# A change to a kernel

A Trainium2 kernel in Tile. Each change is traced through the code before it is run; then its result is given, and at the end why.

## The inputs

From the reference program:

~~~python
kernel_name = 'mk_conv_seq_d2_conv_nchw128_9ff37a'
~~~

The reference program's inputs, by name, type and shape:

~~~text
x: float32 [16, 128, 56, 56]
L0_conv_pos_w: float32 [128, 1, 3, 3]
L0_conv_pos_b: float32 [128]
L0_conv_ln1_g: float32 [128]
L0_conv_ln1_b: float32 [128]
L0_conv_qkv_w: float32 [128, 384]
L0_conv_qkv_b: float32 [384]
L0_conv_lepe_w: float32 [128, 1, 5, 5]
L0_conv_lepe_b: float32 [128]
L0_conv_wo_w: float32 [128, 128]
L0_conv_wo_b: float32 [128]
L0_conv_ln2_g: float32 [128]
L0_conv_ln2_b: float32 [128]
L0_conv_mlp_w1: float32 [128, 384]
L0_conv_mlp_b1: float32 [384]
L0_conv_mlp_w2: float32 [384, 128]
L0_conv_mlp_b2: float32 [128]
L1_conv_conv_w: float32 [128, 128, 3, 3]
L1_conv_conv_b: float32 [128]
L1_conv_gn_w: float32 [128]
L1_conv_gn_b: float32 [128]
L1_conv_in_proj_w: float32 [64, 16]
L1_conv_conv1d_w: float32 [32, 1, 4]
L1_conv_conv1d_b: float32 [32]
L1_conv_x_proj_w: float32 [33, 32]
L1_conv_dt_proj_w: float32 [32, 1]
L1_conv_dt_proj_b: float32 [32]
L1_conv_A_log: float32 [32, 16]
L1_conv_D: float32 [32]
L1_conv_out_proj_w: float32 [16, 32]
~~~

## The kernel

This version passes the check below. Parts that the changes do not touch are left out, as marked.

~~~python
from contextlib import ExitStack
from functools import partial
import numpy as np
import concourse.bass as bass
import concourse.tile as tile
from concourse import mybir
from concourse._compat import with_exitstack
F32 = mybir.dt.float32
U32 = mybir.dt.uint32
AF = mybir.ActivationFunctionType
ALU = mybir.AluOpType
AX = mybir.AxisListType
PSUM = bass.MemoryType.PSUM
P = 128
H = W = 56
HW = H * W
WIN = 7
NW = WIN * WIN
WP = 64
BLK = 448
NBLK = HW // BLK
HEADS = 4
HD = 32
TOPK = 4
HID = 384
SCALE = P ** -0.5
LN_EPS = 1e-6
GN_EPS = 1e-5
EXP_LN = "natural_log_exp_and_others"
SILU = "silu_and_others"
_PERM = np.concatenate([np.arange(0, P, 2), np.arange(1, P, 2)])
def _vectors(cols):
    return np.ascontiguousarray(np.stack(cols, axis=1))
# ... lines 34 to 47 left out
def _layer0_constants():
    mean = np.full((P, P), 1.0 / P, np.float32)
    return {"k_ident": np.eye(P, dtype=np.float32), "k_mean": mean, "k_centre": np.eye(P, dtype=np.float32) - mean}
_J, _L4, _D8 = np.arange(P) // 32, np.arange(P) // 8 % 4, np.arange(P) % 8
_D = 8 * _J + _D8
# ... lines 53 to 114 left out
def _load(nc, pool, ap, name):
    t = pool.tile(list(ap.shape), F32, tag=name, name=name)
    nc.sync.dma_start(t, ap)
    return t
def _act_set(tc, name):
    tc.keep_in_program_order(tc.nc.scalar.preload_act_table_set(name))
def _chain(tc, start):
    last = {}
    for i in tc.nc.cur_bb.bb.instructions[start:]:
        before = last.get(i.engine)
        if before is not None:
            tc.add_manual_dep(
                i, before, mybir.DependencyInfo(mybir.DependencyClass.NoSync, mybir.DependencyReason.DATA),
                reason="program order",
            )
        last[i.engine] = i.name
class Convolution:
    def __init__(self, nc, pool, t, x1):
        self.nc, self.t, self.x1, self.tails = nc, t, x1, {}
        self.pad = pool.tile([P, H + 2, W + 2], F32, tag="pad", name="pad")
        self.second = pool.tile([P, H + 2, W + 2], F32, tag="y", name="y")
        self.y = self.second.rearrange("c h w -> c (h w)")
        self.weights = pool.tile([P, 9, P], F32, tag="conv", name="conv")
        self.vec = pool.tile(list(t["b_vec"].shape), F32, tag="vec1", name="vec1")
        self.tails[0] = pool.tile([P, 64], F32, tag="tail0", name="tail_0")
    def bring(self):
        self.nc.sync.dma_start(self.weights, self.t["b_conv"])
        self.nc.sync.dma_start(self.vec, self.t["b_vec"])
    def load(self, b):
        self.nc.sync.dma_start(self.pad[:, 1 : H + 1, 1 : W + 1], self.x1[b].rearrange("c (h w) -> c h w", w=W))
    def taps(self, bank, i, taps):
        for k in taps:
            dy, dx = divmod(k, 3)
            self.nc.tensor.matmul(
                bank[:, 0:BLK], lhsT=self.weights[:, k, :],
                rhs=self.pad[:, 8 * i + dy : 8 * i + dy + 8, dx : dx + W], start=(k == 0), stop=(k == 8),
            )
    def keep(self, bank, b, i):
        y, tail, at, bias = self.y, self.tails[b], i * BLK, self.vec[:, 0:1]
        def put(dst, rows, src):
            self.nc.scalar.activation(dst[rows], bank[rows, src], AF.Identity, bias=bias[rows])
        lo, hi = slice(0, 64), slice(64, P)
        if i == NBLK - 1:
            put(y[:, at : HW - 64], lo, slice(0, BLK - 64))
            put(tail, lo, slice(BLK - 64, BLK))
        else:
            put(y[:, at : at + BLK], lo, slice(0, BLK))
        if i == 0:
            put(tail, hi, slice(0, 64))
            put(y[:, 0 : BLK - 64], hi, slice(64, BLK))
        else:
            put(y[:, at - 64 : at + BLK - 64], hi, slice(0, BLK))
@with_exitstack
def layer0(ctx: ExitStack, tc: tile.TileContext, x, t, x1, conv):
    nc = tc.nc
    NB = x.shape[0]
    AHEAD = 5
    OPS = [("begin", 0)] + [(kind, k) for k in range(1, 8) for kind in ("product", "sum")]
    xv = x.rearrange("b (c two) h w -> b two c h w", two=2)
    cst = ctx.enter_context(tc.tile_pool(name="l0c", bufs=1))
    w1 = ctx.enter_context(tc.tile_pool(name="l0w1", bufs=1))
    w2 = ctx.enter_context(tc.tile_pool(name="l0w2", bufs=2))
    w3 = ctx.enter_context(tc.tile_pool(name="l0w3", bufs=3))
    w6 = ctx.enter_context(tc.tile_pool(name="l0w6", bufs=AHEAD + 1))
    banks = ctx.enter_context(tc.tile_pool(name="l0p", bufs=1, space=PSUM))
    pads = (conv.pad, conv.second)
    for pad in pads:
        for edge in (pad[:, 0, :], pad[:, H + 1, :], pad[:, :, 0], pad[:, :, W + 1]):
            nc.gpsimd.memset(edge, 0.0)
    pos = _load(nc, cst, t["a_pos"], "pos")
    ident = _load(nc, cst, t["k_ident"], "ident0")
    for rows in (slice(0, 27), slice(27, H)):
        for two in range(2):
            nc.sync.dma_start(
                pads[0][64 * two : 64 * two + 64, 1 + rows.start : 1 + rows.stop, 1 : W + 1], xv[0, two][:, rows]
            )
    lep = _load(nc, cst, t["a_lepe"], "lep")
    vec = _load(nc, cst, t["a_vec"], "vec0")
    mean = _load(nc, cst, t["k_mean"], "mean")
    centre = _load(nc, cst, t["k_centre"], "centre")
    wqkv = _load(nc, cst, t["a_qkv"], "wqkv")
    wm1 = _load(nc, cst, t["a_w1"], "wm1")
    wo = _load(nc, cst, t["a_wo"], "wo0")
    wm2 = _load(nc, cst, t["a_w2"], "wm2")
    pos_b, ln1_g, ln1_b, lepe_b, wo_b, ln2_g, ln2_b, mlp_b2 = (vec[:, i : i + 1] for i in range(8))
    def bank(name):
        return banks.tile([P, 512], F32, tag=name, name=name)
    g0, ptt, pvt, po, *sums_ = (bank(k) for k in ("g0", "ptt", "pvt", "po", "lepe0", "lepe1"))
    ps = banks.tile([P, 2, 512], F32, tag="ps", name="ps")
    nc.vector.tensor_scalar_add(pos[:, 4:5], pos[:, 4:5], 1.0)
    diag = conv.weights
    for k in range(9):
        nc.vector.tensor_scalar_mul(diag[:, k, :], ident, pos[:, k : k + 1])
    eps = cst.tile([P, 1], F32, tag="eps0", name="eps0")
    nc.vector.memset(eps, LN_EPS)
    zero = cst.tile([P, 1], F32, tag="zero0", name="zero0")
    nc.vector.memset(zero, 0.0)
    vpads = [cst.tile([P, 12, W + 4], F32, tag=f"vpad{k}", name=f"vpad{k}") for k in range(3)]
    for v in vpads:
        nc.gpsimd.memset(v, 0.0)
    images = [{"b": b, "xh": {}, "y2": {}, "q": {}} for b in range(NB)]
    held = {}
    def load(b, two):
        nc.sync.dma_start(pads[b % 2][64 * two : 64 * two + 64, 1 : H + 1, 1 : W + 1], xv[b, two])
    def tap(im, i, k):
        dy, dx = divmod(k, 3)
        return pads[im["b"] % 2][:, 8 * i + dy : 8 * i + dy + 8, dx : dx + W]
    def fresh(im, i):
        pool = w3 if i in (0, 1, 2, NBLK - 1) else w2
        im["xh"][i] = pool.tile([P, BLK], F32, tag=f"xh{i}", name=f"xh_{im['b']}_{i}")
    def spread_taps(im, i, at, taps):
        if taps[0] == 0:
            fresh(im, i)
        for k in taps:
            nc.tensor.matmul(
                at[:, 0:BLK], lhsT=diag[:, k, :], rhs=tap(im, i, k), start=(k == 0), stop=(k == 8),
                skip_group_check=True,
            )
        if taps[-1] == 8:
            nc.scalar.activation(im["xh"][i], at[:, 0:BLK], AF.Identity, bias=pos_b)
    def begin(im, i, engine):
        fresh(im, i)
        out = im["xh"][i].rearrange("c (h w) -> c h w", w=W)
        engine.tensor_scalar(out, tap(im, i, 0), pos[:, 0:1], pos_b, ALU.mult, ALU.add)
    def position(im, i, taps):
        out = im["xh"][i].rearrange("c (h w) -> c h w", w=W)
        for k in taps:
            nc.vector.scalar_tensor_tensor(out, tap(im, i, k), pos[:, k : k + 1], out, ALU.mult, ALU.add)
    def beside(im, i, op):
        kind, k = OPS[op]
        if kind == "begin":
            begin(im, i, nc.gpsimd)
        elif kind == "product":
            held["tap"] = w1.tile([P, BLK], F32, tag="tap", name=f"tap_{im['b']}_{i}_{k}")
            out = held["tap"].rearrange("c (h w) -> c h w", w=W)
            nc.gpsimd.tensor_scalar(out, tap(im, i, k), pos[:, k : k + 1], zero, ALU.mult, ALU.add)
        else:
            nc.gpsimd.tensor_add(im["xh"][i], im["xh"][i], held["tap"])
    def centred(at, im, i):
        held["pc"] = at[:, 0:BLK]
        nc.tensor.matmul(held["pc"], lhsT=centre, rhs=im["xh"][i], start=True, stop=True)
    def squared(n):
        sq = held["sq"] = w1.tile([P, BLK], F32, tag="sq", name=f"sq_{n}")
        nc.scalar.activation(sq, held["pc"], AF.Square)
    def variance(at):
        held["pv"] = at[:, 0:BLK]
        nc.tensor.matmul(held["pv"], lhsT=mean, rhs=held["sq"], start=True, stop=True)
    def deviation(n):
        rstd = held["rstd"] = w1.tile([P, BLK], F32, tag="rstd", name=f"rstd_{n}")
        nc.scalar.activation(rstd, held["pv"], AF.Ln, bias=eps)
        nc.scalar.activation(rstd, rstd, AF.Exp, scale=-0.5)
    by_row = "c (r w x) -> c w r x"
    def windows(im, i):
        n = f"{im['b']}_{i}"
        y = held["y"] = w1.tile([P, BLK], F32, tag="y1", name=f"y1_{n}")
        nc.vector.tensor_mul(
            y.rearrange("c (w r x) -> c w r x", w=WIN, r=8),
            held["pc"].rearrange(by_row, r=8, w=WIN),
            held["rstd"].rearrange(by_row, r=8, w=WIN),
        )
        if i == 0:
            im["sum"] = w2.tile([P, NW], F32, tag="ysum", name=f"ysum_{n}")
            im["kv"] = w2.tile([P, NW, WP, 2], F32, tag="kv", name=f"kv_{n}")
        nc.vector.tensor_reduce(
            im["sum"][:, WIN * i : WIN * i + WIN], y.rearrange("c (w p) -> c w p", p=WP), AX.X, ALU.add
        )
    def project(at, s):
        held["pq", s] = at[:, 0:BLK]
        nc.tensor.matmul(at[:, 0:BLK], lhsT=wqkv[:, s, :], rhs=held["y"], start=True, stop=True)
    def keep(im, i, s):
        src = held["pq", s].rearrange("c (w p) -> c w p", p=WP)
        if s == 0:
            q = im["q"][i] = w1.tile([P, WIN, WP], F32, tag=f"q{i}", name=f"q_{im['b']}_{i}")
            nc.scalar.activation(q, src, AF.Identity, bias=bias[:, 0:1], scale=SCALE)
        else:
            kv = im["kv"][:, WIN * i : WIN * i + WIN, :, s - 1]
            nc.scalar.activation(kv, src, AF.Identity, bias=bias[:, s : s + 1])
    def sums(im):
        b = im["b"]
        for s in range(2):
            nc.tensor.matmul(g0[:, 64 * s : 64 * s + NW], lhsT=wqkv[:, s, :], rhs=im["sum"], start=True, stop=True)
        qs = held["qs"] = w1.tile([P, 2, NW], F32, tag="qs", name=f"qs_{b}")
        for s, scale in ((0, SCALE), (1, 1.0)):
            nc.scalar.activation(
                qs[:, s, :], g0[:, 64 * s : 64 * s + NW], AF.Identity, bias=bias64[:, s : s + 1], scale=scale
            )
    def route(im):
        b, qs = im["b"], held["qs"]
        out = g0[0:NW, 128 : 128 + NW]
        nc.tensor.matmul(out, lhsT=qs[:, 0, :], rhs=qs[:, 1, :], start=True, stop=True)
        logits = w1.tile([NW, NW], F32, tag="logits", name=f"logits_{b}")
        nc.vector.tensor_copy(logits, out)
        top = w1.tile([NW, 8], F32, tag="top", name=f"top_{b}")
        ix = im["ix"] = w2.tile([NW, 8], U32, tag="ix", name=f"ix_{b}")
        nc.vector.max(top, logits)
        nc.vector.max_index(ix, top, logits)
        nc.vector.tensor_scalar_min(ix, ix, NW - 1)
        line = im["line"] = w1.tile([1, NW, TOPK], U32, tag="line", name=f"line_{b}")
        nc.sync.dma_start(line, ix[:, 0:TOPK])
    def gather(im, w):
        sel = im["sel", w] = w6.tile([P, TOPK, WP, 2], F32, tag="sel", name=f"sel_{im['b']}_{w}")
        if w % 2 == 0:
            n = min(2, NW - w)
            _, im["at"] = nc.values_load_multi_w_load_instructions(
                im["line"][:, w : w + n, :].rearrange("o w j -> o (w j)"), engines=(mybir.EngineType.SP,),
                min_val=0, max_val=NW - 1, skip_runtime_bounds_check_because="the indices are at most 48",
            )
        vs = im["at"][TOPK * (w % 2) :]
        for j in range(TOPK):
            nc.sync.dma_start(
                sel[:, j, :, :].rearrange("c p s -> c (p s)"),
                im["kv"][:, bass.ds(vs[j], 1), :, :].rearrange("c o p s -> c (o p s)"),
            )
    def scores(im, w):
        q, sel = im["q"][w // WIN][:, w % WIN, :], im["sel", w]
        for h in range(HEADS):
            p, s = divmod(h, 2)
            rows = slice(HD * h, HD * h + HD)
            nc.tensor.matmul(
                ps[64 * s : 64 * s + 64, p, 0:256], lhsT=q[rows], rhs=sel[rows, :, :, 0].rearrange("c j p -> c (j p)"), start=True, stop=True
            )
    def largest(im, w):
        st = im["st", w] = w3.tile([P, 3, 2], F32, tag="sst", name=f"sst_{im['b']}_{w}")
        nc.vector.tensor_reduce(st[:, 0, :], ps[:, :, 0:256], AX.X, ALU.max, negate=True)
    def exponentials(im, w):
        st = im["st", w]
        im["e", w] = [w3.tile([P, 256], F32, tag=f"e{p}", name=f"e{p}_{im['b']}_{w}") for p in range(2)]
        for p, e in enumerate(im["e", w]):
            nc.scalar.activation(
                e, ps[:, p, 0:256], AF.Exp, bias=st[:, 0, p : p + 1], accum_out=st[:, 1, p : p + 1]
            )
    def inverse(im, w):
        st = im["st", w]
        nc.vector.reciprocal(st[:, 2, :], st[:, 1, :])
    def weights(im, w):
        for p, e in enumerate(im["e", w]):
            nc.gpsimd.tensor_scalar(e, e, im["st", w][:, 2, p : p + 1], zero, ALU.mult, ALU.add)
    def transpose_values(im, w):
        for k in range(w, w + (1 if w % WIN == WIN - 1 else 2)):
            sel = im["sel", k]
            for h in range(2):
                at = P * (2 * (k - w) + h)
                nc.tensor.transpose(
                    pvt[:, at : at + P], sel[:, 2 * h : 2 * h + 2, :, 1].rearrange("c j p -> c (j p)"), ident
                )
    def keep_values(im, w):
        v = w2.tile([P, 2, 2, P], F32, tag="v", name=f"v_{im['b']}_{w}")
        n = 1 if w % WIN == WIN - 1 else 2
        nc.scalar.copy(v[:, 0:n].rearrange("k n h c -> k (n h c)"), pvt[:, 0 : 2 * P * n])
        for k in range(n):
            im["v", w + k] = v[:, k]
    def transpose_weights(im, w):
        for p, e in enumerate(im["e", w]):
            for h in range(2):
                nc.tensor.transpose(
                    ptt[:, P * (2 * p + h) : P * (2 * p + h + 1)], e[:, h * P : (h + 1) * P], ident
                )
    def keep_weights(im, w):
        at = im["att", w] = w2.tile([P, 2, 2, P], F32, tag="att", name=f"att_{im['b']}_{w}")
        nc.scalar.copy(at.rearrange("k p h q -> k (p h q)"), ptt)
    def attend(im, w):
        at, v = im["att", w], im["v", w]
        out = po[:, (w % WIN) * WP : (w % WIN + 1) * WP]
        for h in range(2):
            for head in range(HEADS):
                p, s = divmod(head, 2)
                rows = slice(HD * head, HD * head + HD)
                nc.tensor.matmul(
                    out[rows], lhsT=v[:, h, rows], rhs=at[:, p, h, s * WP : (s + 1) * WP],
                    start=(h == 0), stop=(h == 1), skip_group_check=True,
                )
    def vpad(im, r):
        return vpads[(im["b"] * NBLK + r) % 3]
    def surround(im, r):
        v = vpad(im, r)
        def put(lines, i, rows):
            nc.gpsimd.tensor_copy(
                v[:, lines, 2 : W + 2].rearrange("c r (w x) -> c w r x", x=8),
                im["kv"][:, WIN * i : WIN * i + WIN, :, 1].rearrange("c w (r x) -> c w r x", x=8)[:, :, rows, :],
            )
        put(slice(2, 10), r, slice(0, 8))
        if r == 0:
            nc.gpsimd.memset(v[:, 0:2, :], 0.0)
        else:
            put(slice(0, 2), r - 1, slice(6, 8))
        if r == NBLK - 1:
            nc.gpsimd.memset(v[:, 10:12, :], 0.0)
        else:
            put(slice(10, 12), r + 1, slice(0, 2))
    def convolve(im, r, k):
        v = vpad(im, r)
        acc = sums_[(im["b"] * NBLK + r) % 2][:, 0:BLK].rearrange("c (h w) -> c h w", w=W)
        dy, dx = divmod(k, 5)
        src = v[:, dy : dy + 8, dx : dx + W]
        if k == 0:
            nc.vector.tensor_scalar(acc, src, lep[:, 0:1], lepe_b, ALU.mult, ALU.add)
            return
        out = acc
        if k == 24:
            lepe = im["lepe", r] = w2.tile([P, BLK], F32, tag="lepe", name=f"lepe_{im['b']}_{r}")
            out = lepe.rearrange("c (h w) -> c h w", w=W)
        nc.vector.scalar_tensor_tensor(out, src, lep[:, k : k + 1], acc, ALU.mult, ALU.add)
    def collect(im, r):
        o = held["o"] = w1.tile([P, BLK], F32, tag="o", name=f"o_{im['b']}_{r}")
        nc.vector.tensor_add(
            o.rearrange("c (r w x) -> c r w x", r=8, w=WIN),
            po[:, 0:BLK].rearrange("c (w r x) -> c r w x", w=WIN, r=8),
            im["lepe", r].rearrange("c (r w x) -> c r w x", r=8, w=WIN),
        )
    def project_out(at):
        held["pw"] = at[:, 0:BLK]
        nc.tensor.matmul(held["pw"], lhsT=wo, rhs=held["o"], start=True, stop=True)
    def residual(im, r):
        xh = im["xh"][r]
        nc.vector.scalar_tensor_tensor(xh, held["pw"], wo_b, xh, ALU.add, ALU.add)
    def second(im, r):
        y2 = im["y2"][r] = w1.tile([P, BLK], F32, tag=f"y2{r}", name=f"y2_{im['b']}_{r}")
        nc.vector.tensor_mul(y2, held["pc"], held["rstd"])
    hidden = (ps[:, 0, :], pvt, ptt)
    def expand(im, i, s):
        if s == 0:
            im["hid", i] = w2.tile([P, 3, BLK], F32, tag="hid", name=f"hid_{im['b']}_{i}")
        ph = hidden[s][:, 0:BLK]
        nc.tensor.matmul(ph, lhsT=wm1[:, s, :], rhs=im["y2"][i], start=True, stop=True)
        nc.scalar.activation(im["hid", i][:, s, :], ph, AF.Gelu, bias=bias[:, 3 + s : 4 + s])
    def contract(im, i, k):
        pm = (g0, po)[k % 2][:, 0:BLK]
        for s in range(3):
            nc.tensor.matmul(pm, lhsT=wm2[:, s, :], rhs=im["hid", i][:, s, :], start=(s == 0), stop=(s == 2))
        r = w3.tile([P, BLK], F32, tag="r", name=f"r_{im['b']}_{i}")
        nc.vector.scalar_tensor_tensor(r, pm, mlp_b2, im["xh"][i], ALU.add, ALU.add)
        nc.sync.dma_start(x1[im["b"]][:, i * BLK : (i + 1) * BLK], r)
    TAPS = (4, 2, 2, 3, 3, 3, 2)
    slot = [0]
    def convolve_on(count):
        for at in range(slot[0], slot[0] + count):
            r = at // 25
            r -= (r - at) % 2
            if 0 <= r < NB * NBLK:
                convolve(images[r // NBLK], r % NBLK, (at - 25 * r) // 2)
        slot[0] += count
    ROUND = NBLK * len(OPS)
    LEAD, FIRST = 41, 20
    ENDS = ((7, 15, 23, 30, 38, 45), (1, 5, 15, 26, 36, 45))
    begun = [ROUND]
    def beside_to(n, count):
        if n < NB:
            while begun[0] < n * ROUND + count:
                at = begun[0] % ROUND
                beside(images[begun[0] // ROUND], at // len(OPS), at % len(OPS))
                begun[0] += 1
    def open_step(im, t):
        scores(im, t)
        largest(im, t)
    def step(im, nxt, t):
        r, c = divmod(t, WIN)
        b = im["b"]
        n = f"{b}_{t}"
        out, row = (im, r - 1) if r else (images[b - 1], NBLK - 1)
        old, new = r > 0 or b > 0, nxt is not None
        if t + AHEAD < NW:
            gather(im, t + AHEAD)
        if t == 0 and early and not new:
            conv.load(0)
        if t in (20, 24) and b + 2 < NB:
            load(b + 2, t // 4 - 5)
        if c < 3 and new and r:
            keep(nxt, r - 1, c)
        if c == 2 and old:
            residual(out, row)
        if c == 3 and old:
            squared(n)
        if c == 4 and old:
            deviation(n)
        if c == 5 and new:
            squared(n)
        if c == 6 and new:
            deviation(n)
        if t > 0 or b == 0:
            open_step(im, t)
        if t > 1:
            attend(im, t - 2)
        if c == 1 and r:
            collect(im, r - 1)
        if c == 4 and old:
            second(out, row)
        if c == 6 and new:
            windows(nxt, r)
        convolve_on(TAPS[c] - 1)
        if new:
            ends, lead = (ENDS[1], LEAD) if b else (ENDS[0], FIRST)
            if t in ends:
                position(nxt, 1 + ends.index(t), (8,))
            if t < 45:
                beside_to(b + 1, lead + -(-(ROUND - lead) * (t + 1) // 45))
            else:
                beside_to(b + 2, 3 * (t - 44) // 2)
        exponentials(im, t)
        inverse(im, t)
        if t in (1, 8, 17, 27):
            surround(im, 3 + (1, 8, 17, 27).index(t))
        if t in (36, 44) and new:
            surround(nxt, (t - 36) // 8)
        weights(im, t)
        if c == 1 and new and r:
            project(g0, 2)
        waits = c in (1, 4, 6)
        if not waits:
            piece(im, nxt, out, row, c, r)
        if t > 0:
            transpose_weights(im, t - 1)
            keep_weights(im, t - 1)
        if c % 2 == 0:
            transpose_values(im, t)
            keep_values(im, t)
        convolve_on(1)
        if waits:
            piece(im, nxt, out, row, c, r)
    def piece(im, nxt, out, row, c, r):
        old, new = r > 0 or im["b"] > 0, nxt is not None
        if c == 0 and new and r:
            project(g0, 1)
        if c == 1 and old:
            project_out(pvt)
        if early and not new:
            first(r if c > 4 else r - 1, {5: (0, 1, 2), 6: (3, 4), 0: (5, 6, 7), 1: (8,)}.get(c, ()))
        if c == 2 and old:
            centred(g0, out, row)
        if c == 3 and old:
            variance(pvt)
        if c == 4 and new:
            centred(g0, nxt, r)
        if c == 5 and new:
            variance(pvt)
        if c == 6 and new:
            project(g0, 0)
    early = NB > 2
    def first(i, taps):
        if i >= 0 and taps:
            conv.taps(g0, i, taps)
            if taps[-1] == 8:
                conv.keep(g0, 0, i)
    def mlp(im, nxt):
        b, last = im["b"], NBLK - 1
        blocks = [(images[b - 1], last)] if b else []
        blocks += [(im, i) for i in range(last)]
        far = images[b + 2] if b + 2 < NB else None
        if nxt:
            keep(nxt, last, 0)
        _act_set(tc, "gelu_and_others")
        count = len(blocks)
        for m in range(count + 1):
            if m == 0:
                attend(im, NW - 2)
            if m == 1:
                attend(im, NW - 1)
                collect(im, last)
                if nxt:
                    sums(nxt)
            if m < count:
                expand(*blocks[m], 0)
                expand(*blocks[m], 1)
            if m == 0:
                transpose_weights(im, NW - 1)
                keep_weights(im, NW - 1)
                if nxt:
                    for s in (1, 2):
                        project(g0, s)
                        keep(nxt, last, s)
                convolve_on(10)
                beside_to(b + 2, 12)
                if nxt:
                    surround(nxt, 2)
                elif early:
                    first(last, range(5, 9))
            if m < count:
                expand(*blocks[m], 2)
            if m == 1 and nxt:
                route(nxt)
            if m == 2 and nxt:
                for w in range(AHEAD):
                    gather(nxt, w)
            if m > 0:
                contract(*blocks[m - 1], m)
            if 1 <= m <= 5:
                convolve_on((7, 7, 6, 6, 6)[m - 1])
            if 1 <= m <= 6:
                beside_to(b + 2, 12 + -(-(LEAD - 12) * m // 6))
            if far and m == 6:
                position(far, 0, (8,))
            if nxt and m == count - 1:
                open_step(nxt, 0)
        _act_set(tc, EXP_LN)
    start = len(nc.cur_bb.bb.instructions)
    _act_set(tc, EXP_LN)
    im = images[0]
    means = {}
    def norm_begun(i):
        centred((g0, ps[:, 0, :])[i % 2], im, i)
        means[i] = held["pc"]
        squared(f"0_{i}")
    for k in range(len(OPS)):
        beside(im, NBLK - 1, k)
    begin(im, 3, nc.vector)
    position(im, 3, range(1, 4))
    spread_taps(im, 0, sums_[1], range(9))
    bias = cst.tile([P, 6], F32, tag="bias", name="bias")
    for i in range(6):
        w, b = (wqkv[:, i, :], ln1_b) if i < 3 else (wm1[:, i - 3, :], ln2_b)
        nc.tensor.matmul(po[:, i : i + 1], lhsT=w, rhs=b, start=True, stop=True)
    norm_begun(0)
    spread_taps(im, 1, sums_[1], range(9))
    if NB > 1:
        load(1, 0)
        load(1, 1)
    nc.vector.tensor_add(bias, po[:, 0:6], vec[:, 8:14])
    nc.vector.tensor_scalar_mul(bias[:, 0:1], bias[:, 0:1], SCALE)
    nc.vector.tensor_scalar_mul(wqkv, wqkv, ln1_g)
    nc.vector.tensor_scalar_mul(wm1, wm1, ln2_g)
    bias64 = cst.tile([P, 2], F32, tag="bias64", name="bias64")
    nc.vector.tensor_scalar_mul(bias64, bias[:, 0:2], float(WP))
    position(im, 3, range(4, 9))
    variance(ptt)
    deviation("0_0")
    norm_begun(1)
    begin(im, 4, nc.vector)
    position(im, 4, (1, 2))
    for i in range(NBLK):
        held["pc"] = means[i]
        windows(im, i)
        if i + 1 < NBLK:
            variance(ptt)
            deviation(f"0_{i + 1}")
        if 0 < i < NBLK - 2:
            if i + 2 == NBLK - 1:
                position(im, i + 2, (8,))
            norm_begun(i + 2)
        if i < 2:
            position(im, 4, range(3 + 3 * i, 6 + 3 * i))
        for s, at in ((0, pvt), (1, po), (2, pvt)):
            project(at, s)
            keep(im, i, s)
        if i in (0, 2):
            spread_taps(im, {0: 2, 2: 5}[i], sums_[1], range(9))
        if i == 0:
            norm_begun(2)
        if i in (1, 2, 3):
            surround(im, i - 1)
        if i > 1:
            if NB > 1:
                beside_to(1, 3 * (i - 1))
            convolve_on((8, 8, 9, 9, 9)[i - 2])
    sums(im)
    route(im)
    for w in range(AHEAD):
        gather(im, w)
    convolve_on(13)
    conv.bring()
    if NB > 1:
        beside_to(1, FIRST)
        position(images[1], 0, (8,))
    for b in range(NB):
        im, nxt = images[b], images[b + 1] if b + 1 < NB else None
        for w in range(NW):
            step(im, nxt, w)
        mlp(im, nxt)
        if b:
            images[b - 1].clear()
    r = NBLK - 1
    project_out(pvt)
    residual(im, r)
    centred(g0, im, r)
    squared("end")
    variance(pvt)
    deviation("end")
    second(im, r)
    _act_set(tc, "gelu_and_others")
    for s in range(3):
        expand(im, r, s)
    contract(im, r, 0)
    _chain(tc, start)
@with_exitstack
def layer1(ctx: ExitStack, tc: tile.TileContext, x1, t, out, conv):
    nc = tc.nc
    NB = out.shape[0]
    outv = out.rearrange("b (c two) h w -> b two c (h w)", two=2)
    cst = ctx.enter_context(tc.tile_pool(name="l1c", bufs=1))
    w1 = ctx.enter_context(tc.tile_pool(name="l1w1", bufs=1))
    w2 = ctx.enter_context(tc.tile_pool(name="l1w2", bufs=2))
    w3 = ctx.enter_context(tc.tile_pool(name="l1w3", bufs=3))
    w4 = ctx.enter_context(tc.tile_pool(name="l1w4", bufs=4))
    dram = ctx.enter_context(tc.tile_pool(name="l1d", bufs=3, space=bass.MemoryType.DRAM))
    ps_a = ctx.enter_context(tc.tile_pool(name="l1pa", bufs=2, space=PSUM))
    ps_x = ctx.enter_context(tc.tile_pool(name="l1px", bufs=1, space=PSUM))
    ps_q = ctx.enter_context(tc.tile_pool(name="l1pq", bufs=1, space=PSUM))
    wx = _load(nc, cst, t["b_wx"], "wx")
    wz = _load(nc, cst, t["b_wz"], "wz")
    wv = _load(nc, cst, t["b_wv"], "wv")
    wbc = _load(nc, cst, t["b_wbc"], "wbc")
    adec = _load(nc, cst, t["b_alog"], "adec")
    mask = _load(nc, cst, t["k_amask"], "amask")
    wo = _load(nc, cst, t["b_wo"], "wo1")
    vec = conv.vec
    ident = _load(nc, cst, t["k_ident"], "ident1")
    gmask = _load(nc, cst, t["k_gmask"], "gmask")
    sel = _load(nc, cst, t["k_sel"], "sel")
    cbm = _load(nc, cst, t["k_cbm"], "cbm")
    gn_w, gn_b, c1_b, d_w, dt_b = (vec[:, i : i + 1] for i in range(1, 6))
    for w, name in ((wx, "b_kx"), (wv, "b_dtw")):
        k = w1.tile(list(w.shape), F32, tag="fold", name=name)
        nc.sync.dma_start(k, t[name])
        nc.vector.tensor_mul(w, w, k)
    nc.scalar.activation(adec, adec, AF.Exp)
    nc.vector.scalar_tensor_tensor(adec, adec, -1.0, mask, ALU.mult, ALU.mult)
    dd = cst.tile([P, P], F32, tag="dd", name="dd")
    nc.vector.tensor_scalar_mul(dd, ident, d_w)
    ends = cst.tile([P, 2, P], F32, tag="ends", name="ends")
    for h in range(2):
        nc.vector.tensor_scalar_mul(ends[:, h, :], ident, vec[:, 6 + h : 7 + h])
    eps = cst.tile([P, 1], F32, tag="eps1", name="eps1")
    nc.vector.memset(eps, GN_EPS)
    neg = cst.tile([P, 1], F32, tag="neg", name="neg")
    nc.vector.memset(neg, -1.0)
    y, tails = conv.y, conv.tails
    pq = [ps_q.tile([P, 512], F32, tag=f"q{k}", name=f"pq{k}") for k in range(2)]
    def convolve(b, i, taps):
        if b not in tails:
            tails[b] = w2.tile([P, 64], F32, tag="tail", name=f"tail_{b}")
        conv.taps(pq[0], i, taps)
        if taps[-1] == 8:
            conv.keep(pq[0], b, i)
    groups = [{"n": f"{b}_{g}", "b": b, "g": g} for b in range(NB) for g in range(NBLK)]
    def own(jp):
        return slice(2 * jp, 2 * jp + 2)
    def sequences(p):
        pt = pq[0][:, :]
        first, g = 7 * p["g"] // 2, p["g"]
        for k in range(4):
            if g == NBLK - 1 and k == 3:
                for r in (0, 64):
                    nc.tensor.matmul(
                        pt[r : r + 64, 384:448], lhsT=tails[p["b"]], rhs=ident[:, r : r + 64],
                        start=True, stop=True,
                    )
            else:
                at = P * (first + k)
                nc.tensor.transpose(pt[:, k * P : (k + 1) * P], y[:, at : at + P], ident)
        p["seq"] = w1.tile([P, BLK], F32, tag="seq", name=f"seq_{p['n']}")
        nc.scalar.copy(p["seq"], pt[:, 64 * (g % 2) : 64 * (g % 2) + BLK])
    def inner(p, which, w, pool, bias):
        p[which] = pool.tile([P, 2, BLK], F32, tag=which, name=f"{which}_{p['n']}")
        _act_set(tc, SILU)
        for h in range(2):
            rows = slice(64 * h, 64 * h + 64) if which == "zs" else slice(0, P)
            nc.tensor.matmul(pq[h][:, 0:BLK], lhsT=w[rows, h, :], rhs=p["seq"][rows], start=True, stop=True)
        for h in range(2):
            nc.scalar.activation(p[which][:, h, :], pq[h][:, 0:BLK], AF.Silu, bias=bias)
    def rate(p, h):
        if h == 0:
            for k in ("dt", "dtx"):
                p[k] = w2.tile([P, 2, BLK], F32, tag=k, name=f"{k}_{p['n']}")
        e, u, ln = (w2.tile([P, BLK], F32, tag=k, name=f"{k}_{p['n']}_{h}") for k in ("e", "u", "ln"))
        p["soft", h] = e, u, ln
        pv = pq[0][:, 0:BLK]
        nc.tensor.matmul(pv, lhsT=wv, rhs=p["xc"][:, h, :], start=True, stop=True)
        nc.scalar.activation(e, pv, AF.Abs, bias=dt_b)
        nc.scalar.activation(p["dt"][:, h, :], pv, AF.Relu, bias=dt_b)
    def rate_exp(p, h):
        e, u, ln = p["soft", h]
        nc.scalar.activation(e, e, AF.Exp, scale=-1.0)
        nc.scalar.activation(u, e, AF.Identity, bias=1.0)
    def rate_log(p, h):
        e, u, ln = p["soft", h]
        nc.scalar.activation(u, u, AF.Identity, bias=neg)
        nc.scalar.activation(ln, e, AF.Ln, bias=1.0)
    def rate_sum(p, h):
        e, u, ln = p["soft", h]
        dt, dtx = p["dt"][:, h, :], p["dtx"][:, h, :]
        nc.gpsimd.tensor_sub(u, u, e)
        nc.gpsimd.tensor_sub(ln, ln, u)
        nc.gpsimd.tensor_add(dt, dt, ln)
        nc.gpsimd.tensor_mul(dtx, dt, p["xc"][:, h, :])
    def gate(p, k):
        pb = pq[k][:, 0:BLK]
        for h in range(2):
            nc.tensor.matmul(
                pb[64 * h : 64 * h + 64], lhsT=wbc[:, k, :], rhs=p["xc"][:, h, :], start=True, stop=True
            )
        s = p["gate", k] = w1.tile([P, BLK], F32, tag="bc"[k] + "s", name=f"{'bc'[k]}s_{p['n']}")
        nc.scalar.copy(s, pb)
        d = p["dram", k] = dram.tile([16, 8, BLK], F32, tag="d" + "bc"[k], name=f"d{'bc'[k]}_{p['n']}")
        nc.sync.dma_start(d.rearrange("s l n -> l s n"), s)
    def bring(p, k, tokens):
        n = len(tokens)
        tile_ = w3.tile([P, 2, BLK], F32, tag="bc"[k] + "b", name=f"{'bc'[k]}b_{p['n']}_{tokens[0]}")
        src = p["dram", k][:, tokens[0] : tokens[0] + n, :].rearrange("s l n -> s (l n)")
        nc.sync.dma_start(
            tile_[:, 0:n, :].rearrange("p l n -> p (l n)"), src.unsqueeze(1).to_broadcast([16, 8, n * BLK])
        )
        for i, l in enumerate(tokens):
            p["gate", k, l] = tile_[:, i, :]
    def product(p):
        p["cb"] = p["gate", 1]
        nc.gpsimd.tensor_mul(p["cb"], p["gate", 0], p["gate", 1])
    def direct(p):
        nc.tensor.matmul(pq[0][:, 0:BLK], lhsT=cbm, rhs=p["cb"], start=True, stop=True)
        p["cbs"] = w1.tile([P, BLK], F32, tag="cbs", name=f"cbs_{p['n']}")
        nc.scalar.copy(p["cbs"], pq[0][:, 0:BLK])
    def direct_mul(p):
        p["ud"] = w1.tile([P, 2, BLK], F32, tag="ud", name=f"ud_{p['n']}")
        nc.gpsimd.tensor_mul(p["ud"], p["dtx"], p["cbs"].unsqueeze(1).to_broadcast([P, 2, BLK]))
    px = {}
    def decay(p, l, jp):
        h, l4 = divmod(l, 4)
        a = p["a", l, jp] = ps_a.tile([P, 2, 512], F32, tag="a", name=f"a_{p['n']}_{l}_{jp}")[:, :, 0:BLK]
        for k in range(2):
            rows = slice(32 * (2 * jp + k), 32 * (2 * jp + k) + 32)
            nc.tensor.matmul(a[:, k, :], lhsT=adec[rows, l4, :], rhs=p["dt"][rows, h, :], start=True, stop=True)
    def decay_exp(p, l, jp):
        nc.scalar.activation(p["a", l, jp], p["a", l, jp], AF.Exp)
    def spread(p, l, jp):
        h, l4 = divmod(l, 4)
        x = ps_x.tile([P, 2, 512], F32, tag="x", name=f"x_{p['n']}_{l}_{jp}")[:, :, 0:BLK]
        for k in range(2):
            rows = slice(32 * (2 * jp + k), 32 * (2 * jp + k) + 32)
            nc.tensor.matmul(x[:, k, :], lhsT=mask[rows, l4, :], rhs=p["dtx"][rows, h, :], start=True, stop=True)
        px["x"] = x
    def inject(p, l, jp):
        if jp == 0:
            p["h", l] = w4.tile([P, 4, BLK], F32, tag="h", name=f"h_{p['n']}_{l}")
        weight = p["gate", 0, l].unsqueeze(1).to_broadcast([P, 2, BLK])
        nc.vector.tensor_mul(p["h", l][:, own(jp), :], px["x"], weight)
    def advance(p, l, jp):
        a, before = p["a", l, jp], p["h", l - 1][:, own(jp), :]
        if l == 7:
            if jp == 0:
                p["h", l] = w4.tile([P, 4, BLK], F32, tag="h", name=f"h_{p['n']}_{l}")
            nc.vector.tensor_mul(p["h", l][:, own(jp), :], a, before)
        else:
            nc.vector.tensor_mul(a, a, before)
    def complete(p, l, jp):
        if l < 7:
            h = p["h", l][:, own(jp), :]
            nc.vector.tensor_add(h, p["a", l, jp], h)
    def weigh(p, l):
        c = p["c", l] = w4.tile([P, 4, BLK], F32, tag="cst", name=f"cst_{p['n']}_{l}")
        nc.gpsimd.tensor_mul(c, p["h", l], p["gate", 1, l].unsqueeze(1).to_broadcast([P, 4, BLK]))
    def gather(p, l):
        h, l4 = divmod(l, 4)
        py = pq[1][:, 0:BLK]
        for j in range(4):
            nc.tensor.matmul(
                py[32 * j : 32 * j + 32], lhsT=sel[:, l4, :], rhs=p["c", l][:, j, :],
                start=False, stop=(l % 4 == 3), skip_group_check=True,
            )
    def skip(p, h):
        nc.tensor.matmul(
            pq[1][:, 0:BLK], lhsT=dd, rhs=p["xc"][:, h, :], start=True, stop=False, skip_group_check=True
        )
        nc.tensor.matmul(
            pq[1][:, 0:BLK], lhsT=ends[:, h, :], rhs=p["ud"][:, h, :], start=False, stop=False, skip_group_check=True
        )
    def collect(p, h):
        if h == 0:
            p["ym"] = w1.tile([P, 2, BLK], F32, tag="ym", name=f"ym_{p['n']}")
        nc.vector.tensor_mul(p["ym"][:, h, :], pq[1][:, 0:BLK], p["zs"][:, h, :])
    xrs = {}
    def project_out(p, part):
        b, g, ym = p["b"], p["g"], p["ym"]
        if g == 0 and part == 0:
            xrs[b] = w2.tile([P, HW], F32, tag="xr", name=f"xr_{b}")
# ... lines 886 to 888 left out
        def product(at, out, cols):
            for h in range(2):
                if out is None:
                    dst = po[64 * h : 64 * h + 64, at : at + 64]
                else:
                    dst = po[out, at + 64 * h : at + 64 * h + 64]
                nc.tensor.matmul(dst, lhsT=ym[:, h, cols], rhs=wo, start=True, stop=True)
# ... lines 896 to 908 left out
    def statistics(b, i):
        if i == 0:
            norms[b] = (
                w2.tile([P, NBLK, 6], F32, tag="stats", name=f"stats_{b}"),
                w2.tile([P, 2], F32, tag="mv", name=f"mv_{b}"),
                w2.tile([P, 6], F32, tag="gst", name=f"gst_{b}"),
            )
        stats, mv, gst = norms[b]
        nc.vector.bn_stats(stats[:, i, :], xrs[b][:, i * BLK : (i + 1) * BLK])
        if i == NBLK - 1:
            nc.vector.bn_aggr(mv, stats)
    def group_mean(b, bank):
        stats, mv, gst = norms[b]
        nc.tensor.matmul(pq[bank][:, 0:1], lhsT=gmask, rhs=mv[:, 0:1], start=True, stop=True)
        nc.scalar.copy(gst[:, 0:1], pq[bank][:, 0:1])
    def deviation(b):
        stats, mv, gst = norms[b]
        nc.gpsimd.tensor_sub(gst[:, 1:2], mv[:, 0:1], gst[:, 0:1])
        nc.gpsimd.tensor_mul(gst[:, 1:2], gst[:, 1:2], gst[:, 1:2])
        nc.gpsimd.tensor_add(gst[:, 1:2], gst[:, 1:2], mv[:, 1:2])
    def group_var(b, bank):
        stats, mv, gst = norms[b]
        nc.tensor.matmul(pq[bank][:, 0:1], lhsT=gmask, rhs=gst[:, 1:2], start=True, stop=True)
        nc.scalar.activation(gst[:, 2:3], pq[bank][:, 0:1], AF.Ln, bias=eps)
        nc.scalar.activation(gst[:, 3:4], gst[:, 2:3], AF.Exp, scale=-0.5)
    def affine(b):
        stats, mv, gst = norms[b]
        nc.gpsimd.tensor_mul(gst[:, 4:5], gst[:, 3:4], gn_w)
        nc.gpsimd.tensor_mul(gst[:, 5:6], gst[:, 0:1], gst[:, 4:5])
        nc.gpsimd.tensor_sub(gst[:, 5:6], gn_b, gst[:, 5:6])
    half = HW // 2
    def residual(b, k):
        pool, tag = (w2, "xr") if b == NB - 1 and k == 1 else (w1, "res")
        res = norms[b, k] = pool.tile([P, half], F32, tag=tag, name=f"res_{b}_{k}")
        nc.sync.dma_start(res[0:64], x1[b][0:64, k * half : (k + 1) * half])
        if k == 0:
            nc.sync.dma_start(res[64:P], x1[b][64:P, 64 : half + 64])
        else:
            nc.sync.dma_start(res[64:P, 0 : half - 64], x1[b][64:P, half + 64 : HW])
            nc.sync.dma_start(res[64:P, half - 64 : half], x1[b][64:P, 0:64])
    def normalise(b, k):
        gst, xr = norms[b][2], xrs[b][:, k * half // 4 : (k + 1) * half // 4]
        nc.scalar.activation(xr, xr, AF.Silu, bias=gst[:, 5:6], scale=gst[:, 4:5])
    def store(b, k, q):
        part = slice(q * half // 2, (q + 1) * half // 2)
        xr = xrs[b][:, k * half : (k + 1) * half][:, part]
        nc.gpsimd.tensor_add(xr, xr, norms[b, k][:, part])
        if k == q == 1:
            xr = xrs[b]
            nc.sync.dma_start(outv[b, 0], xr[0:64])
            nc.sync.dma_start(outv[b, 1, :, 64:HW], xr[64:P, 0 : HW - 64])
            nc.sync.dma_start(outv[b, 1, :, 0:64], xr[64:P, HW - 64 : HW])
# ... lines 961 to 976 left out
    def work(i, k):
        def at(n):
            return groups[n] if 0 <= n < len(groups) else None
        p, nxt, far, prev = at(i), at(i + 1), at(i + 2), at(i - 1)
        pe, dve, pool = [], [], []
        if prev:
# ... lines 983 to 991 left out
            if prev["g"] == NBLK - 1:
                if k == 12 and b < NB - 1:
                    residual(b, 0)
        two = at(i - 2)
        if prev and prev["g"] % 2 and k == 13:
# ... lines 997 to 1016 left out
        for n in range(4, 8):
            past = at(i - n)
            if past and past["g"] == NBLK - 1 and past["b"] < NB - 1 and k == 2:
                pool.append(partial(store, past["b"], (n - 4) // 2, n % 2))
                if n == 5:
                    pool.append(partial(residual, past["b"], 1))
        if p:
            if i == len(groups) - 1 and k in (4, 6):
                residual(p["b"], k // 2 - 2)
            if k == 0:
                pool.append(partial(direct_mul, p))
# ... lines 1028 to 1079 left out
    def state_step(i, k):
        i, k = i + k // 14, k % 14
        return (groups[i], 1 + k // 2, k % 2) if i < len(groups) else None
    def input_step(i, k):
        i, k = i + k // 14, k % 14
        return (groups[i], k // 2, k % 2) if i < len(groups) else None
# ... lines 1086 to 1121 left out
def network(ctx: ExitStack, tc: tile.TileContext, t, out):
    NB = out.shape[0]
    dram = ctx.enter_context(tc.tile_pool(name="dram", bufs=1, space=bass.MemoryType.DRAM))
    x1 = [dram.tile([P, HW], F32, tag=f"x1_{b}", name=f"x1_{b}") for b in range(NB)]
    conv = Convolution(tc.nc, ctx.enter_context(tc.tile_pool(name="conv", bufs=1)), t, x1)
    layer0(tc, t["x"], t, x1, conv)
    layer1(tc, x1, t, out, conv)
def kernel(**inputs):
# ... lines 1130 to 1144 left out
    for name, a in arrays.items():
        t[name] = nc.dram_tensor(name, a.shape, mybir.dt.from_np(a.dtype), kind="ExternalInput").ap()
    out = nc.dram_tensor("out", x.shape, F32, kind="ExternalOutput").ap()
# ... lines 1148 to 1152 left out
~~~

## The check

Each version is built for the chip and then run in the instruction-level simulator with its race detector on. The run must end, and the outputs must be finite and agree with the reference within bounds. A version can fail by a data race, a semaphore race, a deadlock, NaN or inf, wrong values, a read of memory that it has not written, or a refusal by the build. The simulator fills memory that was never written with NaN and refuses most reads of bytes that still belong to an earlier tile. Tile gives a tile its slot at its first write; tiles of one tag take their slots in the order in which the code first writes them, while other ready work may be reordered; a deadlock over slots is found when the kernel is built.

## Change 1, to the kernel above

~~~diff
--- before.py
+++ after.py
@@ -349,17 +349,16 @@
     def weights(im, w):
         for p, e in enumerate(im["e", w]):
             nc.gpsimd.tensor_scalar(e, e, im["st", w][:, 2, p : p + 1], zero, ALU.mult, ALU.add)
-    def transpose_values(im, w):
-        for k in range(w, w + (1 if w % WIN == WIN - 1 else 2)):
+    def transpose_values(im, w, n):
+        for k in range(w, w + n):
             sel = im["sel", k]
             for h in range(2):
                 at = P * (2 * (k - w) + h)
                 nc.tensor.transpose(
                     pvt[:, at : at + P], sel[:, 2 * h : 2 * h + 2, :, 1].rearrange("c j p -> c (j p)"), ident
                 )
-    def keep_values(im, w):
+    def keep_values(im, w, n):
         v = w2.tile([P, 2, 2, P], F32, tag="v", name=f"v_{im['b']}_{w}")
-        n = 1 if w % WIN == WIN - 1 else 2
         nc.scalar.copy(v[:, 0:n].rearrange("k n h c -> k (n h c)"), pvt[:, 0 : 2 * P * n])
         for k in range(n):
             im["v", w + k] = v[:, k]
@@ -480,8 +479,6 @@
             load(b + 2, t // 4 - 5)
         if c < 3 and new and r:
             keep(nxt, r - 1, c)
-        if c == 2 and old:
-            residual(out, row)
         if c == 3 and old:
             squared(n)
         if c == 4 and old:
@@ -496,11 +493,14 @@
             attend(im, t - 2)
         if c == 1 and r:
             collect(im, r - 1)
+        if c == 2 and old:
+            residual(out, row)
+        if c == 6 and new:
+            windows(nxt, r)
+        convolve_on(1)
         if c == 4 and old:
             second(out, row)
-        if c == 6 and new:
-            windows(nxt, r)
-        convolve_on(TAPS[c] - 1)
+        convolve_on(TAPS[c] - 2)
         if new:
             ends, lead = (ENDS[1], LEAD) if b else (ENDS[0], FIRST)
             if t in ends:
@@ -511,22 +511,23 @@
                 beside_to(b + 2, 3 * (t - 44) // 2)
         exponentials(im, t)
         inverse(im, t)
-        if t in (1, 8, 17, 27):
-            surround(im, 3 + (1, 8, 17, 27).index(t))
-        if t in (36, 44) and new:
-            surround(nxt, (t - 36) // 8)
+        if t in (3, 10, 17, 26):
+            surround(im, 3 + (3, 10, 17, 26).index(t))
+        if t in (38, 45) and new:
+            surround(nxt, (t - 38) // 7)
         weights(im, t)
         if c == 1 and new and r:
             project(g0, 2)
-        waits = c in (1, 4, 6)
+        waits = c in (1, 2, 4, 6)
         if not waits:
             piece(im, nxt, out, row, c, r)
         if t > 0:
             transpose_weights(im, t - 1)
             keep_weights(im, t - 1)
-        if c % 2 == 0:
-            transpose_values(im, t)
-            keep_values(im, t)
+        if c in (0, 2, 3, 5):
+            w = {0: 0, 2: 1, 3: 3, 5: 5}[c]
+            transpose_values(im, 7 * r + w, 2 if c else 1)
+            keep_values(im, 7 * r + w, 2 if c else 1)
         convolve_on(1)
         if waits:
             piece(im, nxt, out, row, c, r)
~~~

### Trace

1. Hunks in diff order.
- `transpose_values` and `keep_values` take `n`. They touch PSUM tile `pvt` (one bank, 512 fp32), tag `v` (2 slots) and `im["v", …]`.
- `residual` at c==2 moves behind `attend` and `collect`. It reads `pvt` through `held["pw"]` and writes `xh`.
- `windows` (c==6) moves ahead, and `convolve_on(TAPS[c] - 1)` splits into 1 and `TAPS[c] - 2`, around `second`. These touch the `lepe0/1` banks and `vpads`.
- `surround` moves to t = 3, 10, 17, 26 and 38, 45. It touches `vpads` (3) and `kv`.
- `waits` gains c==2, so `piece` at c==2 (`centred(g0, …)`) runs at the end of the step.
- Value transposes move from c = 0, 2, 4, 6 to c = 0, 2, 3, 5. They touch `pvt`, `sel` (6 slots) and `v`.

2. Window coverage. With c→w of 0→0, 2→1, 3→3, 5→5 and counts 1, 2, 2, 2, a row covers windows 0; 1,2; 3,4; 5,6. All seven are written once. For r = 6 the last call is t = 47, windows 47 and 48. Columns reach `2*P*2 = 512`, the size of `pvt`. `attend(im, t - 2)` reads window 1 at c==3 (kept at c==2), window 3 at c==5 (kept at c==3) and window 5 at the next c==0 (kept at c==5). Each name exists before its first read.

3. Do two `v` slots suffice? The order is A(0) at c0, B(1,2) at c2, C(3,4) at c3, D(5,6) at c5. C takes A's slot, and A was last read by `attend` at c2. D takes B's, last read at c4. The next A takes C's, last read at c6, and the next B takes D's, last read at c1. At the image end D (47,48) is read in `mlp` by `attend(im, NW - 2)` and `attend(im, NW - 1)`, and B of the next image comes later. Closed.

4. Does `sel` deadlock? `gather(im, t + AHEAD)` at step t writes the slot of window t-1 (6 slots). Window 1 is now transposed at t = 2, later in the code than `gather(7)` at t = 2. That DMA therefore waits for PE's transposes of `sel[1]`. On PE before them stand `scores(2)`, `attend(0)` and `transpose_weights(1)`, which use `sel[2]`, `v` and `att`; none waits for window 7 or for a later SP instruction. `_chain` orders each engine only against itself, so SP waits while PE proceeds. Windows 2 to 6 are transposed at or before their own step. No cycle results.

5. Convolution counts. Each step still totals `TAPS[c]`, and `convolve_on(0)` for TAPS 2 is an empty range. Slot at t = 0 is 43 + 13 = 56, with 19 per row. Block r runs from 25r to 25r+48, so `surround(r)` must fall where 25r-26 ≤ S ≤ 25r.
- t = 3: S = 56+8+2 = 66, allowed 49 to 75.
- t = 10: 85, allowed 74 to 100.
- t = 17: 104, allowed 99 to 125.
- t = 26: 56+57+14+2 = 129, allowed 124 to 150.
- t = 38 (r = 7): 161, allowed 149 to 175.
- t = 45 (r = 8): 180, allowed 174 to 200.

For `nxt`, t = 38 needs `kv` blocks 0 and 1, and t = 45 needs up to 2; `keep(nxt, r - 1, 2)` at c==2 of rows 5 and 6 has already passed blocks 4 and 5. The `vpads` contents stay right.

6. `residual` at c==2. `project_out(pvt)` is issued at the end of c==1, where no transposes run. `residual` reads it at c==2 ahead of `transpose_values` in the same step. `pvt` is intact for that read.

7. `g0` with the late `centred` at c==2. `keep(nxt, r - 1, 2)` reads `g0` at the start of c==2, `centred(g0, out, row)` writes it at the end, and `squared(n)` reads it at c==3. `second` reads `held["pc"]` at c==4 before `centred(g0, nxt, r)` at the end of that step. `windows` reads at c==6 before `project(g0, 0)`. No `g0` value is lost.

8. `pvt` at c==3 and c==5. Does any other live value sit in it when transposes now run there? `piece` holds `if c == 3 and old: variance(pvt)` and `if c == 5 and new: variance(pvt)`. The result stays in `pvt[:, 0:448]` as `held["pv"]` until `deviation(n)` at c==4 or c==6, in the following step: `nc.scalar.activation(rstd, held["pv"], AF.Ln, bias=eps)`. Before the change, steps 3 and 5 had no value transposes, and those of steps 4 and 6 came after `deviation`.

Now `waits = c in (1, 2, 4, 6)` omits 3 and 5, so at c==5 the order is: `piece` → `variance(pvt)`; `transpose_weights`; `transpose_values(im, 7 * r + 5, 2)`, which writes columns 0 to 511 of `pvt`; `keep_values`. At c==6 `deviation` reads the same columns.

9. Could an ordering save the variance? `_chain` keeps PE in code order, so the matmul precedes the four transposes, and the PSUM page of the Trainium skill says matmuls complete in program order. On ScalarE, `keep_values` precedes `deviation`. `pvt` is one long-lived tile from `bank`, so Tile orders the accesses as written and sees neither a stale tile nor a race. Every schedule hands `deviation` the transposed v values.

10. What does that give? With a next image this happens at t = 5 and 6 of image 0. Even with one image, c==3 at t = 10 with `old` true does the same. The transposed entries are v projections with bias, of both signs, and `eps` is 1e-6. `AF.Ln` of a negative number is NaN, `AF.Exp` keeps it, and `windows` or `second` multiplies it into `y` or `y2`. It then spreads through the projection matmuls into `kv`, or through the MLP into `x1`, and on into the output.

11. Remaining places. Operand kinds and engines are unchanged, and no tile grows. `project_out`, `work` and others are partly left out, but they do not bear on `pvt` in layer 0.

12. Weighing. The overwritten variance is certain on every schedule; the late `sel` reader only delays a DMA. The logarithm of zero-centred data makes non-finite values far likelier than merely wrong finite ones. The forecast is a build that completes, then NaN from `deviation`, with wrong finite values the lesser alternative.

Verdict before the run: it produces NaN or inf (chance of passing: 3 in 100).

### Result

The version produced NaN or inf.

~~~text
NonfiniteError: dt.float32@pvt_133_set:[[512, 128], [1, 448]]_acted has 28452 nan elements, 49.61635044642857%
~~~

## Trying a fix

Step 8 names this fault. The message's `[[512, 128], [1, 448]]` is `pvt[:, 0:448]`, the `AF.Ln` input in `deviation`; 28452 of its 57344 results are NaN, 49.6 per cent, as zero-centred transposed values would give. `waits` must also hold back `variance(pvt)` at c==3 and c==5.

~~~diff
--- before.py
+++ after.py
@@ -519,5 +519,5 @@
         if c == 1 and new and r:
             project(g0, 2)
-        waits = c in (1, 2, 4, 6)
+        waits = c > 0
         if not waits:
             piece(im, nxt, out, row, c, r)
~~~

At c==3 and c==5 `variance(pvt)` now follows `keep_values`, and `deviation` reads it at c==4 or c==6, where no value transposes run. `sq` and `g0` stay live long enough, and the optional `first` keeps its order. Slot counts, `surround` windows and bank space are unchanged. The remaining risk is a second fault hidden behind the NaN, but the recount of `v`, `sel`, `lepe` and `vpads` finds none. Chance of passing: 93 in 100.

The patched version passed the check.

The pass confirms that `variance(pvt)` behind `keep_values` keeps the variance for `deviation`; the patched version was not run on a chip. It cures the fault and keeps the new places of the value transposes. It gives up the variance matmul's place ahead of both sets of transposes in steps 3 and 5. `c > 0` also delays `first` at c==5, which uses `g0`; holding back only the two `variance(pvt)` calls would also do.

## Why change 1 failed

The rule that decides comes from the code: one long-lived tile must keep the variance from its matmul until `deviation` reads it a step later. Before the change, `if c % 2 == 0:` protected it, since the transposes of steps 4 and 6 came after that read. A chip would lose it too: the code fixes this order, and the PSUM page of the Trainium skill has matmuls complete in program order.

The trace in hindsight. The forecast was right. Step 8 decided it, and steps 9 and 10 carried it to NaN. The recounts hold: S = 66, 85, 104, 129, 161 and 180 lie in their ranges, with two `v` slots and six `sel` slots.

Step 6 is false in "where no transposes run": at c==1 `transpose_weights(im, t - 1)` runs before `project_out(pvt)`, though into `ptt`, so its conclusion stands. Step 4 is loose in saying that the three PE calls use `sel[2]`, `v` and `att`: `transpose_weights(1)` reads `e` and writes `ptt`. Neither waits for window 7, so that conclusion stands too.

The first result settles that the build ends and that Ln gives NaN. Both signs in step 10 was a guess about data, borne out by the share of NaN. The patched version keeps the late `sel` read, the two `v` slots, the moved `surround` calls, `residual` and the late `centred`, and it passed, which agrees with steps 2 to 7 on these as a whole; no run tested one of them alone. No second fault showed.

To carry over. When PSUM writes move to other steps of a software pipeline, list every value held in that bank from its matmul to its last read, a reader one step later included, and check that no new write to its bytes falls between.
